# A change to a kernel

A Trainium2 kernel in Tile for eight cores. Each change is traced through the code before it is run; then its result is given, and at the end why.

## The inputs

From the reference program:

~~~python
kernel_name = 'mk_xattn_ffn_d1_seqx_r4_4917d7'
~~~

The reference program's inputs, by name, type and shape, before any split over the cores:

~~~text
x: bfloat16 [16, 256, 256]
ctx_768: bfloat16 [16, 256, 192]
L0_xattn_w_q: bfloat16 [256, 1024]
L0_xattn_w_k: bfloat16 [192, 1024]
L0_xattn_w_v: bfloat16 [192, 1024]
L0_xattn_w_o: bfloat16 [1024, 256]
L0_xattn_b_o: bfloat16 [256]
L0_ffn_router_w: bfloat16 [256, 8]
L0_ffn_router_b: bfloat16 [8]
L0_ffn_w1: bfloat16 [8, 256, 1024]
L0_ffn_b1: bfloat16 [8, 1024]
L0_ffn_w2: bfloat16 [8, 1024, 256]
L0_ffn_b2: bfloat16 [8, 256]
~~~

## The kernel

This version passes the check below.

~~~python
import concourse.bass as bass
from concourse import mybir
from concourse.alu_op_type import AluOpType as A
from concourse.bass import IndirectOffsetOnAxis
AF = mybir.ActivationFunctionType
AX = mybir.AxisListType
BF = mybir.dt.bfloat16
F32 = mybir.dt.float32
U32 = mybir.dt.uint32
CORES = ("core_a", "core_b", "hbm")
NT = 4
NSL = 5
ROW = 136
EPS = 1e-5
BIG = 65536.0
EXT = 272
CR = 1.5 * 2.0 ** 30
def input_shard_spec():
    return {
        "x": (CORES, None, None),
        "ctx_768": (CORES, None, None),
        "L0_ffn_w1": (CORES, None, None),
        "L0_ffn_b1": (CORES, None),
        "L0_ffn_w2": (CORES, None, None),
        "L0_ffn_b2": (CORES, None),
    }
def kernel(tc, ins, outs):
    nc = tc.nc
    out = outs[0]
    V, S, P, T = nc.vector, nc.scalar, nc.gpsimd, nc.tensor
    with (
        tc.sbuf_pool(name="const", bufs=1) as cp,
        tc.sbuf_pool(name="work", bufs=2) as wp,
        tc.sbuf_pool(name="prob", bufs=4) as pp,
        tc.psum_pool(name="ps_s", bufs=2) as ps_s,
        tc.psum_pool(name="ps_o", bufs=1) as ps_o,
        tc.psum_pool(name="ps_m", bufs=2) as ps_m,
        tc.tile_pool(name="dram", bufs=1, space=bass.MemoryType.DRAM) as dp,
    ):
        pid = V.partition_id()
        def load(eng, name, shape, src, dt=BF):
            t = cp.tile(shape, dt, name=name)
            eng.dma_start(out=t[:], in_=src)
            return t
        x_src = ins["x"].rearrange("b (t p) d -> p b t d", p=128)
        c_src = ins["ctx_768"].rearrange("b (t p) d -> p b t d", p=128)
        wk_src = ins["L0_xattn_w_k"].rearrange("(k p) n -> p k n", p=96)
        wv_src = ins["L0_xattn_w_v"].rearrange("(k p) n -> p k n", p=96)
        wq_src = ins["L0_xattn_w_q"].rearrange("(k p) n -> p k n", p=128)
        xt = [cp.tile([128, 2, 256], BF, name=f"xt{b}") for b in range(2)]
        ctx = [cp.tile([128, 2, 192], BF, name=f"ctx{b}") for b in range(2)]
        wk, wv, wq = [], [], []
        nc.sync.dma_start(out=xt[0][:], in_=x_src[:, 0])
        nc.scalar.dma_start(out=ctx[0][:], in_=c_src[:, 0])
        sl = [slice(h * 512, (h + 1) * 512) for h in range(2)]
        wk.append(load(nc.sync, "wk0", [96, 2, 512], wk_src[:, :, sl[0]]))
        wv.append(load(nc.scalar, "wv0", [96, 2, 512], wv_src[:, :, sl[0]]))
        wq.append(load(nc.sync, "wq0", [128, 2, 512], wq_src[:, :, sl[0]]))
        nc.sync.dma_start(out=xt[1][:], in_=x_src[:, 1])
        wv.append(load(nc.sync, "wv1", [96, 2, 512], wv_src[:, :, sl[1]]))
        nc.sync.dma_start(out=ctx[1][:], in_=c_src[:, 1])
        wk.append(load(nc.sync, "wk1", [96, 2, 512], wk_src[:, :, sl[1]]))
        wq.append(load(nc.sync, "wq1", [128, 2, 512], wq_src[:, :, sl[1]]))
        S.preload_act_table_set("natural_log_exp_and_others")
        epst = cp.tile([128, 1], F32, name="epst")
        V.memset(epst[:], EPS)
        mhalf = cp.tile([128, 1], F32, name="mhalf")
        P.memset(mhalf[:], -0.5)
        onesb = cp.tile([128, 128], BF, name="onesb")
        V.memset(onesb[:], 1.0)
        ident = cp.tile([128, 128], BF, name="ident")
        P.affine_select(out=ident[:], in_=onesb[:], pattern=[[-1, 128]], compare_op=A.is_equal,
                        fill=0.0, base=0, channel_multiplier=1)
        bo = load(nc.sync, "bo", [128, 256], ins["L0_xattn_b_o"][None, :].broadcast_to([128, 256]))
        rw = cp.tile([128, 2, 9], BF, name="rw")
        P.memset(rw[:, :, 8:9], 1.0)
        nc.sync.dma_start(out=rw[:, :, 0:8], in_=ins["L0_ffn_router_w"].rearrange("(k p) n -> p k n", p=128))
        boc = load(nc.sync, "boc", [128, 2], ins["L0_xattn_b_o"].rearrange("(k p) -> p k", p=128))
        rb = load(nc.sync, "rb", [128, 8], ins["L0_ffn_router_b"][None, :].broadcast_to([128, 8]))
        wo = cp.tile([128, 8, EXT], BF, name="wo")
        nc.sync.dma_start(out=wo[:, :, 0:256], in_=ins["L0_xattn_w_o"].rearrange("(k p) n -> p k n", p=128))
        bocb = cp.tile([128, 2, 128], BF, name="bocb")
        P.tensor_copy(bocb[:], boc[:, :, None].broadcast_to([128, 2, 128]))
        b1 = load(nc.sync, "b1", [128, 8], ins["L0_ffn_b1"].rearrange("o (m p) -> p (o m)", p=128))
        b2 = load(nc.sync, "b2", [1, 256], ins["L0_ffn_b2"][:, :])
        w1 = load(nc.sync, "w1", [128, 2, 1024], ins["L0_ffn_w1"].rearrange("o (k p) n -> p (o k) n", p=128))
        w2 = load(nc.sync, "w2", [128, 8, 256], ins["L0_ffn_w2"].rearrange("o (k p) n -> p (o k) n", p=128))
        def konst(name, shape, dt, pattern, base, cm):
            t = cp.tile(shape, dt, name=name)
            P.iota(t[:], pattern=pattern, base=base, channel_multiplier=cm, allow_small_or_imprecise_dtypes=True)
            return t
        mones = cp.tile([128, 128], BF, name="mones")
        P.memset(mones[:], -1.0)
        ntri = cp.tile([128, 128], BF, name="ntri")
        P.affine_select(out=ntri[:], in_=mones[:], pattern=[[-1, 128]], compare_op=A.is_gt,
                        fill=0.0, base=0, channel_multiplier=1)
        P.affine_select(out=ntri[:], in_=ntri[:], pattern=[[-1, 128]], compare_op=A.not_equal,
                        fill=-BIG, base=0, channel_multiplier=1)
        iota1 = konst("iota1", [128, 128, 8], BF, [[1, 128], [0, 8]], 1, 0)
        iotac = konst("iotac", [128, NSL], F32, [[128, NSL]], int(CR), 0)
        kinds = cp.tile([128, 32, 2], F32, name="kinds")
        for b in range(2):
            P.iota(kinds[:].rearrange("p (r b j) k -> p r b j k", b=2, j=2)[:, :, b, :, 0], pattern=[[256, 8], [128, 2]],
                   base=b * 2048 - 8192, channel_multiplier=0, allow_small_or_imprecise_dtypes=True)
        P.iota(kinds[:, :, 1], pattern=[[0, 32]], base=0, channel_multiplier=1, allow_small_or_imprecise_dtypes=True)
        ones32 = cp.tile([128, 32], F32, name="ones32")
        P.memset(ones32[:], 1.0)
        xs = cp.tile([128, NSL, ROW], F32, name="xs")
        P.memset(xs[:], 0.0)
        Yb = dp.tile([4096, 256], BF, name="Yb")
        b1f = cp.tile([128, 8], F32, name="b1f")
        P.tensor_copy(b1f[:], b1[:])
        xb = cp.tile([128, NT, EXT], F32, name="xb")
        def late():
            P.memset(xb[:, :, 264:EXT], 0.0)
            for b in range(2):
                P.tensor_tensor(xb[:, 2 * b:2 * b + 2, 0:256], xt[b][:], bo[:, None, :].broadcast_to([128, 2, 256]), A.add)
        def late_zero():
            zero = cp.tile([128, 2048], BF, name="zero")
            P.memset(zero[:], 0.0)
            for i in range(4):
                nc.gpsimd.dma_start(out=Yb[i * 1024:(i + 1) * 1024, :].rearrange("(p f) d -> p (f d)", p=128), in_=zero[:])
        rs1 = []
        def ln_stats(src, js, nm):
            n = len(js)
            st = cp.tile([128, n, 6], F32, name="st" + nm)
            mv = cp.tile([128, n, 2], F32, name="mv" + nm)
            for i, j in enumerate(js):
                V.bn_stats(st[:, i, :], src[:, j, 0:256])
            for i, j in enumerate(js):
                V.bn_aggr(mv[:, i, :], st[:, i, :])
            rs = cp.tile([128, n], F32, name="rs" + nm)
            if nm in ("x0", "r1"):
                lv = cp.tile([128, n], F32, name="lv" + nm)
                S.activation(lv[:], mv[:, :, 1], AF.Ln, bias=epst[:])
                S.activation(rs[:], lv[:], AF.Exp, scale=-0.5)
            else:
                P.tensor_tensor(rs[:], mv[:, :, 1], epst[:].broadcast_to([128, n]), A.add)
                last = P.tensor_tensor(rs[:], rs[:], mhalf[:].broadcast_to([128, n]), A.pow)
                if nm == "x1":
                    rs1.append(last.ins)
            return mv, rs
        cT = [cp.tile([96, 2, 256], BF, name=f"cT{b}") for b in range(2)]
        xT = [cp.tile([128, 2, 256], BF, name=f"xT{b}") for b in range(2)]
        def ctx_T(b):
            pc = ps_m.tile([128, 2, 256], BF, name="pc", tag="m")
            for k in range(2):
                for j in range(2):
                    T.transpose(pc[0:96, k, j * 128:(j + 1) * 128], ctx[b][:, j, k * 96:(k + 1) * 96], ident[:])
            (S.copy if b == 0 else V.tensor_copy)(cT[b][:], pc[0:96])
        def norm_x(b, st):
            mv, rs = st
            xh = cp.tile([128, 2, 256], BF, name=f"xh{b}")
            for j in range(2):
                V.tensor_scalar(xh[:, j, :], xt[b][:, j, :], mv[:, j, 0:1], rs[:, j:j + 1], A.subtract, A.mult)
            return xh
        def x_T(b, xh):
            pc = ps_m.tile([128, 2, 256], BF, name="pc", tag="m")
            for k in range(2):
                for j in range(2):
                    T.transpose(pc[:, k, j * 128:(j + 1) * 128], xh[:, j, k * 128:(k + 1) * 128], ident[:])
            V.tensor_copy(xT[b][:], pc[:])
        vv = cp.tile([128, NT, 1024], BF, name="vv")
        aT = cp.tile([128, 8, 512], BF, name="aT")
        ls = cp.tile([128, 16, 256], F32, name="ls")
        def warm(n):
            ps = ps_s.tile([128, 2, 2, 256], F32, name="ps", tag="s")
            for _ in range(n):
                T.matmul(ps[:, 0, 0, 0:128], onesb[:], onesb[:], start=True, stop=True)
        def proj0(w, inT, nm):
            pk = ps_s.tile([128, 2, 2, 256], F32, name="p0" + nm, tag="s")
            ts = []
            for hp in range(2):
                for k in range(2):
                    T.matmul(pk[:, hp, 0, :], w[0][:, k, hp * 128:(hp + 1) * 128], inT[:, k, :], start=(k == 0), stop=(k == 1))
            for hp in range(2):
                t = cp.tile([128, 256], BF, name=f"{nm}{hp}")
                (V.tensor_copy if nm == "q0" and hp == 0 else S.copy)(t[:], pk[:, hp, 0, :])
                ts.append(t[:])
            return ts
        def proj_qk(b, hp):
            h, c = hp // 4, slice((hp % 4) * 128, (hp % 4 + 1) * 128)
            pk = ps_m.tile([128, 2, 256], F32, name="pk", tag="m")
            for k in range(2):
                T.matmul(pk[:, 0, :], wk[h][:, k, c], cT[b][:, k, :], start=(k == 0), stop=(k == 1))
            for k in range(2):
                T.matmul(pk[:, 1, :], wq[h][:, k, c], xT[b][:, k, :], start=(k == 0), stop=(k == 1))
            kq = pp.tile([128, 2, 256], BF, name="kq")
            V.tensor_copy(kq[:], pk[:])
            return kq[:, 0, :], kq[:, 1, :]
        def proj_v(j, h):
            pv = ps_o.tile([128, 512], F32, name="pv", tag="o0")
            t = slice((j % 2) * 128, (j % 2 + 1) * 128)
            for k in range(2):
                T.matmul(pv[:], cT[j // 2][:, k, t], wv[h][:, k, :], start=(k == 0), stop=(k == 1))
            return lambda eng: eng(vv[:, j, h * 512:(h + 1) * 512], pv[:])
        def scores(kq):
            ps = ps_s.tile([128, 2, 2, 256], F32, name="ps", tag="s")
            for kt in range(2):
                for h in range(2):
                    r = slice(h * 64, (h + 1) * 64)
                    T.matmul(ps[:, h, kt, :], kq[0][r, kt * 128:(kt + 1) * 128], kq[1][r, :], start=True, stop=True)
            pT = pp.tile([128, 2, 2, 256], BF, name="pT")
            S.activation(pT[:].rearrange("p a b c -> p (a b c)"), ps[:].rearrange("p a b c -> p (a b c)"), AF.Exp, scale=0.125)
            return pT
        def attnv(s, pTs):
            b, hp0 = divmod(2 * s, 8)
            su = ps_o.tile([128, 2, 256], F32, name="su", tag="o0")
            av = ps_o.tile([128, 2, 256], F32, name="av", tag="o1")
            for i in range(2):
                for kt in range(2):
                    for h in range(2):
                        T.matmul(su[h * 64:(h + 1) * 64, i, :], onesb[:, 0:64], pTs[i][:, h, kt, :],
                                 start=(kt == 0), stop=(kt == 1))
            for i in range(2):
                for kt in range(2):
                    for h in range(2):
                        c = (2 * (hp0 + i) + h) * 64
                        T.matmul(av[h * 64:(h + 1) * 64, i, :], vv[:, 2 * b + kt, c:c + 64], pTs[i][:, h, kt, :],
                                 start=(kt == 0), stop=(kt == 1))
            l = ls[:, 2 * s:2 * s + 2, :]
            S.activation(l, su[:], AF.Ln)
            rc = wp.tile([128, 2, 256], F32, name="rc")
            S.activation(rc[:], l, AF.Exp, scale=-1.0)
            return lambda: V.tensor_tensor(aT[:, hp0:hp0 + 2, b * 256:(b + 1) * 256], av[:], rc[:], A.mult)
        x2 = cp.tile([128, NT, EXT], F32, name="x2")
        hx = cp.tile([128, NT, ROW], F32, name="hx")
        csn = cp.tile([128, 8], F32, name="csn")
        woT = cp.tile([128, 2, 1024], BF, name="woT")
        def wo_T(k):
            pc = ps_m.tile([128, 1024], BF, name="pc", tag="m")
            for hp in range(8):
                T.transpose(pc[:, hp * 128:(hp + 1) * 128], wo[:, hp, k * 128:(k + 1) * 128], ident[:])
            V.tensor_copy(woT[:, k, :], pc[:])
        def xraw_T(b):
            pc = ps_m.tile([128, 2, 256], BF, name="pc", tag="m")
            for k in range(2):
                for j in range(2):
                    T.transpose(pc[:, k, j * 128:(j + 1) * 128], xt[b][:, j, k * 128:(k + 1) * 128], ident[:])
            xr = cp.tile([128, 2, 256], BF, name=f"xr{b}")
            S.copy(xr[:], pc[:])
            return xr
        def router_weights(xrs):
            pb = ps_m.tile([128, 13, 9], F32, name="pb", tag="m")
            for hp in range(8):
                for k in range(2):
                    T.matmul(pb[:, hp, :], woT[:, k, hp * 128:(hp + 1) * 128], rw[:, k, :], start=(k == 0), stop=(k == 1))
            for k in range(2):
                T.matmul(pb[:, 8, :], onesb[:], rw[:, k, :], start=(k == 0), stop=(k == 1))
            for j in range(NT):
                for k in range(2):
                    T.matmul(pb[:, 9 + j, :], xrs[j // 2][:, k, (j % 2) * 128:(j % 2 + 1) * 128], rw[:, k, :], start=(k == 0), stop=False)
                for k in range(2):
                    T.matmul(pb[:, 9 + j, :], bocb[:, k, :], rw[:, k, :], start=False, stop=(k == 1))
            G = cp.tile([128, 13, 9], F32, name="G")
            V.tensor_copy(G[:], pb[:])
            P.tensor_scalar(csn[:], G[:, 8, 0:8], -1.0 / 256, None, A.mult)
            w8 = cp.tile([128, 13, 8], F32, name="w8")
            P.tensor_tensor(w8[:], G[:, :, 8:9].broadcast_to([128, 13, 8]), csn[:, None, :].broadcast_to([128, 13, 8]), A.mult)
            P.tensor_tensor(w8[:], w8[:], G[:, :, 0:8], A.add)
            P.tensor_copy(wo[:, :, 256:264], w8[:, 0:8, :])
            P.tensor_tensor(wo[:, :, 264:272], w8[:, 0:8, :], wo[:, :, 256:264], A.subtract)
            P.tensor_copy(xb[:, :, 256:264], w8[:, 9:13, :])
        def w_o(j, hps=range(8), pw=None):
            if pw is None:
                pw = ps_m.tile([128, EXT], F32, name="pw", tag="m")
            for hp in hps:
                T.matmul(pw[:], aT[:, hp, j * 128:(j + 1) * 128], wo[:, hp, :], start=(hp == 0), stop=(hp == 7))
            if hps[-1] == 7:
                V.tensor_tensor(x2[:, j, :], pw[:], xb[:, j, :], A.add)
            return pw
        sel = cp.tile([128, 8, NT], BF, name="sel")
        lgs = {}
        def select(b):
            js = (2 * b, 2 * b + 1)
            mv, rs = ln_stats(x2, js, f"r{b}")
            lg = cp.tile([128, 2, 8], F32, name=f"lg{b}")
            mx = cp.tile([128, 2, 8], F32, name=f"mx{b}")
            V.tensor_tensor(lg[:], x2[:, 2 * b:2 * b + 2, 256:264], x2[:, 2 * b:2 * b + 2, 264:272], A.add)
            for i in range(2):
                V.scalar_tensor_tensor(lg[:, i, :], lg[:, i, :], rs[:, i:i + 1], rb[:], A.mult, A.add)
            for i in range(2):
                V.max(mx[:, i, :], lg[:, i, :])
            V.tensor_tensor(sel[:, :, 2 * b:2 * b + 2].rearrange("p e j -> p j e"), lg[:], mx[:, :, 1:2].broadcast_to([128, 2, 8]), A.is_ge)
            lgs[b] = mv, rs, lg, mx
        def gates(b):
            mv, rs, lg, mx = lgs[b]
            dl = cp.tile([128, 2, 8], F32, name=f"dl{b}")
            V.tensor_tensor(dl[:], lg[:], mx[:, :, 0:1].broadcast_to([128, 2, 8]), A.subtract)
            ex = cp.tile([128, 2, 8], F32, name=f"ex{b}")
            last_exp = S.activation(ex[:], dl[:], AF.Exp)
            for i in range(2):
                (V if b else P).tensor_scalar(hx[:, 2 * b + i, 0:128].bitcast(BF), x2[:, 2 * b + i, 0:256], mv[:, i, 0:1], rs[:, i:i + 1], A.subtract, A.mult)
            sm = cp.tile([128, 2], F32, name=f"sm{b}")
            V.reduce_sum(sm[:], ex[:], axis=AX.X)
            rc4 = cp.tile([128, 2], F32, name=f"rc4{b}")
            V.reciprocal(rc4[:], sm[:])
            for i in range(2):
                V.tensor_scalar(hx[:, 2 * b + i, 128:136], ex[:, i, :], rc4[:, i:i + 1], None, A.mult)
            return last_exp
        X = dp.tile([4096, ROW], F32, name="X")
        M = cp.tile([128, 8, NT], BF, name="M")
        Yr = [cp.tile([128, 8, 2, 256], BF, name=f"Yr{b}") for b in range(2)]
        fin = [cp.tile([128, 2, 256], BF, name=f"fin{b}") for b in range(2)]
        every = [cp.tile([128, 8, 2, 256], BF, name=f"every{b}") for b in range(2)]
        shared = [t[:] for t in (M, X, *Yr, *every)]
        with tc.collective(replica_groups=[list(range(8))], shared_outs=shared, sems=8) as cc:
            def dispatch(b):
                n = cc.remote_dma_broadcast_einops(X[b * 2048:(b + 1) * 2048, :], hx[:, 2 * b:2 * b + 2, :], remote_sem=cc.sems[2 + b],
                                                   repeat="R p j f -> S (R j p) f")
                cc.wait_inc(cc.sems[2 + b], n, acquire=[X[:]])
            vjobs = [(1, 0), (0, 1), (1, 1), (2, 0), (3, 0), (2, 1), (3, 1), ()]
            ET = mybir.EngineType
            with tc.manual_schedule(engines={ET.PE, ET.Activation, ET.DVE}):
                warm(20)
                xh = norm_x(0, ln_stats(xt[0], range(2), "x0"))
                ctx_T(0)
                warm(6)
                x_T(0, xh)
                k0 = proj0(wk, cT[0], "k0")
                kqs = list(zip(k0, proj0(wq, xT[0], "q0")))
                proj_v(0, 0)(V.tensor_copy)
                pTs, xrs, pws, mult = {}, [], None, {}
                for s in range(8):
                    pTs[s] = [scores(kq) for kq in kqs]
                    if s > 1:
                        mult[s - 2]()
                    if vjobs[s]:
                        proj_v(*vjobs[s])(V.tensor_copy)
                    if s < 7:
                        b, hp = divmod(2 * s + 2, 8)
                        kqs = [proj_qk(b, hp), proj_qk(b, hp + 1)]
                    if s > 0:
                        mult[s - 1] = attnv(s - 1, pTs[s - 1])
                    if s == 0:
                        st = ln_stats(xt[1], range(2), "x1")
                    if s == 1:
                        ctx_T(1)
                        xh = norm_x(1, st)
                    if s == 2:
                        x_T(1, xh)
                    if s == 3:
                        with tc.issue_after(rs1[0]):
                            late()
                            late_zero()
                    if s in (3, 4):
                        wo_T(s - 3)
                        xrs.append(xraw_T(s - 3))
                    if s == 5:
                        router_weights(xrs)
                    if s == 6:
                        w_o(0)
                        w_o(1)
                    if s == 7:
                        select(0)
                        pws = [w_o(j, range(4)) for j in (2, 3)]
                        mult[6]()
                mult[7] = attnv(7, pTs[7])
                for j in (2, 3):
                    w_o(j, range(4, 6), pws[j - 2])
                mult[7]()
                for j in (2, 3):
                    w_o(j, range(6, 8), pws[j - 2])
                gates(0)
                select(1)
                n = cc.remote_dma_broadcast_einops(M[:], sel[:], remote_sem=cc.sems[0], rearrange="R p S j -> S p R j")
                cc.wait_inc(cc.sems[0], n, acquire=[M[:]])
                dispatch(0)
                last_exp = gates(1)
                dispatch(1)
            with tc.issue_after(last_exp.ins):
                S.preload_act_table(AF.Gelu)
            pp1 = ps_o.tile([128, 2, 32], F32, name="pp1", tag="o0")
            T.matmul(pp1[:, 1, :], onesb[:], M[:], start=True, stop=True)
            T.matmul(pp1[:, 0, :], ntri[:], M[:], start=True, stop=True)
            sc = cp.tile([128, 32], F32, name="sc")
            V.tensor_tensor_scan(sc[:], ones32[:], pp1[:, 1], 0.0, A.mult, A.add)
            w = cp.tile([128, 32], F32, name="w")
            V.tensor_tensor(w[:], sc[:], pp1[:, 0], A.add)
            t = cp.tile([128, 32], F32, name="t")
            V.tensor_scalar(t[:], w[:], BIG - 64.5, CR, A.add, A.add)
            t2 = cp.tile([128, 32], F32, name="t2")
            V.tensor_scalar(t2[:], t[:], CR, BIG, A.subtract, A.subtract)
            bb = cp.tile([128, 32], BF, name="bb")
            V.tensor_tensor(bb[:], w[:], t2[:], A.subtract)
            oha = cp.tile([128, 32, NSL], F32, name="oha")
            V.tensor_tensor(oha[:], t[:, :, None].broadcast_to([128, 32, NSL]), iotac[:, None, :].broadcast_to([128, 32, NSL]), A.is_equal)
            rhs = cp.tile([128, 32, 2, NSL], BF, name="rhs")
            for k in range(2):
                P.tensor_tensor(rhs[:, :, k, :], oha[:], kinds[:, :, k:k + 1].broadcast_to([128, 32, NSL]), A.mult)
            pi = ps_o.tile([128, 2, NSL], F32, name="pi", tag="o1")
            for q in range(4):
                ohb = cp.tile([128, 128, 8], BF, name=f"ohb{q}")
                V.tensor_tensor(ohb[:], iota1[:], bb[:, None, 8 * q:8 * q + 8].broadcast_to([128, 128, 8]), A.is_equal)
                for g in range(8):
                    T.matmul(pi[:], ohb[:, :, g], rhs[:, 8 * q + g], start=(q + g == 0), stop=(q + g == 10))
            r5 = cp.tile([128, 2, NSL], F32, name="r5")
            V.tensor_copy(r5[:], pi[:])
            idx = cp.tile([128, NSL], U32, name="idx")
            V.scalar_tensor_tensor(idx[:], r5[:, 0, :], 8192.0, r5[:, 1, :], A.add, A.add)
            for a in range(NSL):
                P.indirect_dma_start(out=xs[:, a, :], out_offset=None, in_=X[:, :],
                                     in_offset=IndirectOffsetOnAxis(ap=idx[:, a:a + 1], axis=0),
                                     bounds_check=4095, oob_is_err=False)
            xsT = cp.tile([128, 2, 640], BF, name="xsT")
            gate = cp.tile([128, NSL, 1], F32, name="gate")
            for a in range(NSL):
                pc = ps_m.tile([128, 2, 128], BF, name="pcs", tag="m")
                for k in range(2):
                    T.transpose(pc[:, k, :], xs[:, a, k * 64:(k + 1) * 64].bitcast(BF), ident[:])
                V.tensor_copy(xsT[:, :, a * 128:(a + 1) * 128], pc[:])
                V.tensor_copy(gate[:, a, :], xs[:, a, bass.ds(pid + 128, 1)])
            hT = cp.tile([128, 8, 640], BF, name="hT")
            ys = cp.tile([128, NSL, 256], BF, name="ys")
            for lo_, hi_ in ((0, 256), (256, 640)):
                for m in range(8):
                    ph = ps_s.tile([128, 512], F32, name="ph", tag="s")
                    for k in range(2):
                        T.matmul(ph[:, 0:hi_ - lo_], w1[:, k, m * 128:(m + 1) * 128], xsT[:, k, lo_:hi_], start=(k == 0), stop=(k == 1))
                    S.activation(hT[:, m, lo_:hi_], ph[:, 0:hi_ - lo_], AF.Gelu, bias=b1f[:, m:m + 1])
                for a in range(lo_ // 128, hi_ // 128):
                    py = ps_o.tile([128, 256], F32, name="py", tag=f"o{a % 2}")
                    T.matmul(py[:], onesb[0:1, :], b2[:], start=True, stop=False)
                    for m in range(8):
                        T.matmul(py[:], hT[:, m, a * 128:(a + 1) * 128], w2[:, m, :], start=False, stop=(m == 7))
                    V.tensor_scalar(ys[:, a, :], py[:], gate[:, a, :], None, A.mult)
                    st = P.indirect_dma_start(out=Yb[:, :], out_offset=IndirectOffsetOnAxis(ap=idx[:, a:a + 1], axis=0),
                                              in_=ys[:, a, :], in_offset=None, bounds_check=4095, oob_is_err=False)
                    if a > 0:
                        tc.declare_no_dep(st.ins, group="scatter", reason="the scatters write different rows")
                    tc.add_to_no_dep_group("scatter", st.ins)
            ns = [cc.remote_dma_broadcast_einops(Yr[b][:], Yb[b * 2048:(b + 1) * 2048, :], remote_sem=cc.sems[4 + b],
                                                 rearrange="R (S j p) f -> S p R j f", sizes={"j": 2, "p": 128}) for b in range(2)]
            for b in range(2):
                cc.wait_inc(cc.sems[4 + b], ns[b], acquire=[Yr[b][:]])
                pf = ps_m.tile([128, 512], F32, name="pf", tag="m")
                for r in range(8):
                    T.matmul(pf[:], ident[:], Yr[b][:, r].rearrange("p a b -> p (a b)"), start=(r == 0), stop=(r == 7))
                V.tensor_tensor(fin[b][:], pf[:].rearrange("p (a b) -> p a b", a=2), x2[:, 2 * b:2 * b + 2, 0:256], A.add)
                n = cc.remote_dma_broadcast_einops(every[b][:], fin[b][:], remote_sem=cc.sems[6 + b], repeat="R p j f -> S p R j f")
                cc.wait_inc(cc.sems[6 + b], n, acquire=[every[b][:]])
                for j in range(2):
                    (nc.sync if j == 0 else nc.scalar).dma_start(
                        out=out[:, :, :].rearrange("(r b) (j p) f -> b j p r f", b=2, p=128)[b, j], in_=every[b][:, :, j, :])
~~~

## The check

Each version is built for the chip and then run in the instruction-level simulator with its race detector on. The run must end, and the outputs must be finite and agree with the reference within bounds. A version can fail by a data race, a semaphore race, a deadlock, NaN or inf, wrong values, a read of memory that it has not written, or a refusal by the build. The simulator fills memory that was never written with NaN and refuses most reads of bytes that still belong to an earlier tile. Tile gives a tile its slot at its first write; tiles of one tag take their slots in the order in which the code first writes them, while other ready work may be reordered; a deadlock over slots is found when the kernel is built. The race detector takes semaphore waits and drains, with what follows from them, as order. Queue order serves between TensorE's matmuls and transposes, except in the row-tile case below; on another engine it does not order a compute instruction's write after an earlier compute instruction's read, whatever the distance. It also counts as data races, when nothing orders them, two engines on one PSUM bank and 32-partition quadrant, reads included; two matmuls from different row tiles of one tiling mode into one bank and quadrant; and two Pool instructions in which different Q7 cores both read or both write the same 16 partitions, the cores being counted from each operand's start partition. A wait on an engine's compute instruction covers its earlier compute instructions. Most reads of SBUF or PSUM bytes last written under another tensor's name are refused, padding included.

## Change 1, to the kernel above

~~~diff
--- before.py
+++ after.py
@@ -13,6 +13,7 @@
 ROW = 136
 EPS = 1e-5
 BIG = 65536.0
+LIMIT = 1e15
 EXT = 272
 CR = 1.5 * 2.0 ** 30
 def input_shard_spec():
@@ -32,6 +33,7 @@
         tc.sbuf_pool(name="const", bufs=1) as cp,
         tc.sbuf_pool(name="work", bufs=2) as wp,
         tc.sbuf_pool(name="prob", bufs=4) as pp,
+        tc.sbuf_pool(name="safe", bufs=1) as sp,
         tc.psum_pool(name="ps_s", bufs=2) as ps_s,
         tc.psum_pool(name="ps_o", bufs=1) as ps_o,
         tc.psum_pool(name="ps_m", bufs=2) as ps_m,
@@ -120,18 +122,22 @@
             P.memset(zero[:], 0.0)
             for i in range(4):
                 nc.gpsimd.dma_start(out=Yb[i * 1024:(i + 1) * 1024, :].rearrange("(p f) d -> p (f d)", p=128), in_=zero[:])
-        rs1 = []
+        rs1, tiles = [], {}
+        def kept(nm, shape):
+            if nm not in tiles:
+                tiles[nm] = cp.tile(shape, F32, name=nm)
+            return tiles[nm]
         def ln_stats(src, js, nm):
             n = len(js)
-            st = cp.tile([128, n, 6], F32, name="st" + nm)
-            mv = cp.tile([128, n, 2], F32, name="mv" + nm)
+            st = kept("st" + nm, [128, n, 6])
+            mv = kept("mv" + nm, [128, n, 2])
             for i, j in enumerate(js):
                 V.bn_stats(st[:, i, :], src[:, j, 0:256])
             for i, j in enumerate(js):
                 V.bn_aggr(mv[:, i, :], st[:, i, :])
-            rs = cp.tile([128, n], F32, name="rs" + nm)
+            rs = kept("rs" + nm, [128, n])
             if nm in ("x0", "r1"):
-                lv = cp.tile([128, n], F32, name="lv" + nm)
+                lv = kept("lv" + nm, [128, n])
                 S.activation(lv[:], mv[:, :, 1], AF.Ln, bias=epst[:])
                 S.activation(rs[:], lv[:], AF.Exp, scale=-0.5)
             else:
@@ -178,14 +184,14 @@
                 (V.tensor_copy if nm == "q0" and hp == 0 else S.copy)(t[:], pk[:, hp, 0, :])
                 ts.append(t[:])
             return ts
-        def proj_qk(b, hp):
+        def proj_qk(b, hp, pool=pp):
             h, c = hp // 4, slice((hp % 4) * 128, (hp % 4 + 1) * 128)
             pk = ps_m.tile([128, 2, 256], F32, name="pk", tag="m")
             for k in range(2):
                 T.matmul(pk[:, 0, :], wk[h][:, k, c], cT[b][:, k, :], start=(k == 0), stop=(k == 1))
             for k in range(2):
                 T.matmul(pk[:, 1, :], wq[h][:, k, c], xT[b][:, k, :], start=(k == 0), stop=(k == 1))
-            kq = pp.tile([128, 2, 256], BF, name="kq")
+            kq = pool.tile([128, 2, 256], BF, name="kq")
             V.tensor_copy(kq[:], pk[:])
             return kq[:, 0, :], kq[:, 1, :]
         def proj_v(j, h):
@@ -194,14 +200,16 @@
             for k in range(2):
                 T.matmul(pv[:], cT[j // 2][:, k, t], wv[h][:, k, :], start=(k == 0), stop=(k == 1))
             return lambda eng: eng(vv[:, j, h * 512:(h + 1) * 512], pv[:])
-        def scores(kq):
+        acc = cp.tile([128, 2, 12], F32, name="acc")
+        def scores(i, kq):
             ps = ps_s.tile([128, 2, 2, 256], F32, name="ps", tag="s")
             for kt in range(2):
                 for h in range(2):
                     r = slice(h * 64, (h + 1) * 64)
                     T.matmul(ps[:, h, kt, :], kq[0][r, kt * 128:(kt + 1) * 128], kq[1][r, :], start=True, stop=True)
             pT = pp.tile([128, 2, 2, 256], BF, name="pT")
-            S.activation(pT[:].rearrange("p a b c -> p (a b c)"), ps[:].rearrange("p a b c -> p (a b c)"), AF.Exp, scale=0.125)
+            S.activation(pT[:].rearrange("p a b c -> p (a b c)"), ps[:].rearrange("p a b c -> p (a b c)"), AF.Exp, scale=0.125,
+                         accum_out=acc[:, i // 8, i % 8:i % 8 + 1])
             return pT
         def attnv(s, pTs):
             b, hp0 = divmod(2 * s, 8)
@@ -221,8 +229,47 @@
             l = ls[:, 2 * s:2 * s + 2, :]
             S.activation(l, su[:], AF.Ln)
             rc = wp.tile([128, 2, 256], F32, name="rc")
-            S.activation(rc[:], l, AF.Exp, scale=-1.0)
+            S.activation(rc[:], l, AF.Exp, scale=-1.0, accum_out=acc[:, b, 8 + s % 4:9 + s % 4])
             return lambda: V.tensor_tensor(aT[:, hp0:hp0 + 2, b * 256:(b + 1) * 256], av[:], rc[:], A.mult)
+        def unsafe(b):
+            ok = cp.tile([128, 12], BF, name=f"ok{b}")
+            V.tensor_scalar(ok[:], acc[:, b, :], LIMIT, None, A.is_lt)
+            pk = ps_m.tile([128, 12], F32, name="pk", tag="m")
+            T.matmul(pk[0:1, :], onesb[:, 0:1], ok[:], start=True, stop=True)
+            cnt = cp.tile([1, 1], mybir.dt.int32, name=f"cnt{b}")
+            cf = cp.tile([1, 1], F32, name=f"cf{b}")
+            V.reduce_sum(cf[:], pk[0:1, :], axis=AX.X)
+            V.tensor_copy(cnt[:], cf[:])
+            return nc.values_load(cnt[0:1, 0:1], min_val=0, max_val=128 * 12) != 128 * 12
+        def safe_attention(b):
+            for hp in range(8):
+                kq = proj_qk(b, hp, sp)
+                for h in range(2):
+                    r = slice(h * 64, (h + 1) * 64)
+                    ps = ps_m.tile([128, 2, 256], F32, name="pss", tag="m")
+                    for qt in range(2):
+                        T.matmul(ps[:, qt, :], kq[1][r, qt * 128:(qt + 1) * 128], kq[0][r, :], start=True, stop=True)
+                    nm = sp.tile([128, 2], F32, name="nm")
+                    V.reduce_max(nm[:], ps[:], axis=AX.X)
+                    V.tensor_scalar(nm[:], nm[:], -0.125, None, A.mult)
+                    p = sp.tile([128, 2, 256], BF, name="psafe")
+                    sm = sp.tile([128, 2], F32, name="smsafe")
+                    for qt in range(2):
+                        S.activation(p[:, qt, :], ps[:, qt, :], AF.Exp, scale=0.125, bias=nm[:, qt:qt + 1], accum_out=sm[:, qt:qt + 1])
+                    V.reciprocal(sm[:], sm[:])
+                    for qt in range(2):
+                        V.tensor_scalar(p[:, qt, :], p[:, qt, :], sm[:, qt:qt + 1], None, A.mult)
+                    pt = ps_m.tile([128, 2, 256], BF, name="ptsafe", tag="m")
+                    for kt in range(2):
+                        for qt in range(2):
+                            T.transpose(pt[:, kt, qt * 128:(qt + 1) * 128], p[:, qt, kt * 128:(kt + 1) * 128], ident[:])
+                    pts = sp.tile([128, 2, 256], BF, name="ptss")
+                    V.tensor_copy(pts[:], pt[:])
+                    av = ps_m.tile([128, 256], F32, name="avsafe", tag="m")
+                    for kt in range(2):
+                        c = (2 * hp + h) * 64
+                        T.matmul(av[r, :], vv[:, 2 * b + kt, c:c + 64], pts[:, kt, :], start=(kt == 0), stop=(kt == 1))
+                    V.tensor_copy(aT[r, hp, b * 256:(b + 1) * 256], av[r, :])
         x2 = cp.tile([128, NT, EXT], F32, name="x2")
         hx = cp.tile([128, NT, ROW], F32, name="hx")
         csn = cp.tile([128, 8], F32, name="csn")
@@ -274,8 +321,7 @@
         def select(b):
             js = (2 * b, 2 * b + 1)
             mv, rs = ln_stats(x2, js, f"r{b}")
-            lg = cp.tile([128, 2, 8], F32, name=f"lg{b}")
-            mx = cp.tile([128, 2, 8], F32, name=f"mx{b}")
+            lg, mx = kept(f"lg{b}", [128, 2, 8]), kept(f"mx{b}", [128, 2, 8])
             V.tensor_tensor(lg[:], x2[:, 2 * b:2 * b + 2, 256:264], x2[:, 2 * b:2 * b + 2, 264:272], A.add)
             for i in range(2):
                 V.scalar_tensor_tensor(lg[:, i, :], lg[:, i, :], rs[:, i:i + 1], rb[:], A.mult, A.add)
@@ -322,7 +368,7 @@
                 proj_v(0, 0)(V.tensor_copy)
                 pTs, xrs, pws, mult = {}, [], None, {}
                 for s in range(8):
-                    pTs[s] = [scores(kq) for kq in kqs]
+                    pTs[s] = [scores(2 * s + i, kq) for i, kq in enumerate(kqs)]
                     if s > 1:
                         mult[s - 2]()
                     if vjobs[s]:
@@ -349,6 +395,8 @@
                     if s == 5:
                         router_weights(xrs)
                     if s == 6:
+                        with tc.If(unsafe(0), preferred_fallthrough_block=False):
+                            safe_attention(0)
                         w_o(0)
                         w_o(1)
                     if s == 7:
@@ -363,6 +411,11 @@
                     w_o(j, range(6, 8), pws[j - 2])
                 gates(0)
                 select(1)
+                with tc.If(unsafe(1), preferred_fallthrough_block=False):
+                    safe_attention(1)
+                    for j in (2, 3):
+                        w_o(j)
+                    select(1)
                 n = cc.remote_dma_broadcast_einops(M[:], sel[:], remote_sem=cc.sems[0], rearrange="R p S j -> S p R j")
                 cc.wait_inc(cc.sems[0], n, acquire=[M[:]])
                 dispatch(0)
~~~

### Trace

1. The hunks, in order.
   - `LIMIT = 1e15` is a constant.
   - Pool `sp`, SBUF, `bufs=1`.
   - `kept(...)` caches const tiles by name; `ln_stats` takes `st`, `mv`, `rs`, `lv` from it.
   - `proj_qk` takes a `pool`.
   - `acc` [128,2,12] F32; `scores(i, kq)` and the Exp of `attnv` write one column each through `accum_out`.
   - `unsafe(b)`: `ok`, a PSUM `pk` of tag "m", `cf`, `cnt`, then a register load.
   - `safe_attention(b)`: PSUM tag "m", tiles of `sp`, writes `aT`.
   - `select` takes `lg`, `mx` from `kept`.
   - The loop passes `2 * s + i`.
   - An `If` at s=6 before `w_o(0)`, and another after `select(1)`, with `w_o` and `select` inside.

2. Columns of `acc`. `scores` writes `acc[:, i // 8, i % 8]`: s=0 gives i=0,1 in row 0; s=3 gives 6,7 in row 0; s=4 gives 8,9, so row 1 columns 0,1; s=7 gives row 1 columns 6,7. `attnv(s)` writes `acc[:, b, 8 + s % 4]`: s=0 column 8, s=3 column 11, s=4 row 1 column 8, s=7 row 1 column 11. Is any column unwritten when `unsafe(0)` reads row 0? `attnv(3)` is called in trip s=4, before s=6. For row 1, `attnv(7)` is called after the loop and `unsafe(1)` follows `select(1)`. All 24 columns are written by ScalarE under the name `acc`, and the VectorE read is a traced dependency.

3. Legality of the accumulator output. The Trainium skill's page on activation tables says the accumulator output sums fp32 results along the free dimension. 1024 elements for `pT` and 512 for `rc` give one fp32 per partition, the shape of the slice. The bf16 main output does not narrow it.

4. `unsafe`. `ok` is 1.0 where `acc` is below 1e15; inf and NaN give 0. The matmul has K=128, M=1, N=12 with `start=True`, output `pk[0:1, :]`, partition 0 in one bank. Each column holds 128 in the safe case. `reduce_sum` on [1,12] gives 1536.0 in F32, exact; the copy to int32 gives 1536, equal to `128 * 12` and within `max_val`. One PSUM input per VectorE instruction holds. `cnt` is in SBUF and written before the load. `ok0`, `ok1`, `cnt0`, `cnt1` have distinct names, so each bufs=1 slot is used once.

5. Which way does the branch go? A sum of 1024 exponentials of ordinary scaled scores stays far under 1e15, and so does the sum of 512 reciprocals. Both `If` bodies are then skipped, and the old data path is unchanged. The bodies must still build and be right.

6. Slots of tag "m" (`bufs=2`, one bank each) at the first `If`. The tiles before it in trip 6 are two `pk` of `proj_qk`, both copied out by VectorE. `pws` is opened only in s=7. So is a slot held over the `If`? No "m" tile remains live. Inside, per `hp`: `pk`, then per head `pss`, `ptsafe`, `avsafe`. `pss` ends with two Exp reads, `ptsafe` with the copy to `pts`, `avsafe` with the copy to `aT`. At most one is live with its successor, so two slots suffice. At the second `If`, `w_o(j, range(6, 8), ...)` has added both `pws` into `x2`, so they are free as well.

7. Tiles held over the first `If`. `mult[5]` comes from `attnv(5)` in trip 6 and is called in trip 7, so `av` (tag o1), `rc`, the two `kq` for s=7 and `pTs[6]` live across it. The branch uses neither o0, o1, nor tag "s", and `proj_qk(b, hp, sp)` takes `kq` from `sp`, not from the four slots of `pp`. No slot wait inside can depend on code after the branch.

8. `sp` with one slot per tag. `kq` of hp=1 is written after the score matmuls of hp=0, h=1. `nm`, `psafe`, `smsafe`, `ptss` of h=1 come after the last reads of h=0 in code order: Exp reads `nm`, the transposes read `p`, the `avsafe` matmuls read `pts`. Each release is in earlier code, so no cycle appears.

9. Arithmetic of the safe path. `ps[q, qt, k]` is lhsT = Q columns, rhs = K. Maxima over k give [128,2]; `nm` is -max/8; Exp uses scale 0.125 and this bias; `sm` has two columns, both written. Transposing p gives [k, q] in BF16 output with BF16 input, 128-wide pairs. `av[r, :]` sums over kt with V columns `(2 * hp + h) * 64`, as in `attnv`. For b=0, `vv[:, 0:2]` is complete by s=2; for b=1, (3,1) is done in s=6. The copy `aT[r]` starts at partition 0 or 64 on both sides.

10. PSUM rules. The two `pss` matmuls of one h share a row tile (64 rows) and write different columns of one bank. h=1 has another row tile, with a later allocation separated by VectorE and ScalarE reads that Tile waits on. `pss` is 2 KiB, a whole bank and no more. `av` rows outside `r` are never read.

11. Rewritten tiles in the second body. `w_o(j)` restarts with `start=(hp == 0)` and stores `x2 = pw + xb`, not a second addition. `select(1)` rewrites `str1`, `mvr1`, `rsr1`, `lvr1`, `lg1`, `mx1`, `sel`. Would a second `cp.tile` of the same name wait on a slot that `gates(1)` still needs? `kept` returns the first tile, so no second tile is made, and `lgs[1]` names the same tiles. `sel` is sent only after the branch.

12. Control flow. The bodies hold only TensorE, ScalarE and VectorE work; no remote DMA or `wait_inc` lies inside, so cores taking different branches still meet the same semaphore counts. `rs1[0]` with its `issue_after` is wholly before the first `If`; `last_exp` and its follower are after the second. Pool's late work at s=3 waits only on earlier work.

13. Space. `sp` adds roughly 3.2 KiB and the const tiles a few hundred bytes. The largest tiles (`ls`, `Yr`, `every`, `hT`, `vv`, `aT`) and the rest come to about 175 KiB, well under 208.

14. Weighing. No fault is established. The riskiest access is the use of shared tiles inside an `If` while `av`, `kq` and `pT` live across it; `proj_qk(b, hp, sp)` and the confinement to tag "m" close it. What remains is the builder's handling of a branch inside a manual schedule and a collective, which the printed lines do not decide. The forecast is a pass.

Verdict before the run: it passes the check (chance of passing: 77 in 100).

### Result

The version passed the check.

## Why change 1 passed

A near version deadlocked:

~~~text
concourse.bass_interp.DeadlockException: Deadlock detected!
Tile kq_784 (needed by I-778, BassTileConditionalBlock from kernel.py::394) is waiting for a slot of tag 'kq' (without tag= or offset=, a tile's tag is its name) of pool 'prob' (bufs=4); only 2 of that tag's slots are held (by kq_726, kq_733), but this control-flow block can't start until as many are free as its body uses.
If the tiles on a line above must be live at the same time, raise bufs= for their tag or give some of them another tag.
Core 0, ins I-1220, InstMatmult from kernel.py::310 deadlocked waiting for instruction I-809, InstTensorCopy from kernel.py::267 to complete in instruction I-1220
[cut]
~~~

From that version to this one (the hunks that bear on the fault; 2 others are left out):

~~~diff
--- before.py
+++ after.py
@@ -34,4 +34,5 @@
         tc.sbuf_pool(name="work", bufs=2) as wp,
         tc.sbuf_pool(name="prob", bufs=4) as pp,
+        tc.sbuf_pool(name="safe", bufs=1) as sp,
         tc.psum_pool(name="ps_s", bufs=2) as ps_s,
         tc.psum_pool(name="ps_o", bufs=1) as ps_o,
@@ -180,5 +185,5 @@
                 ts.append(t[:])
             return ts
-        def proj_qk(b, hp):
+        def proj_qk(b, hp, pool=pp):
             h, c = hp // 4, slice((hp % 4) * 128, (hp % 4 + 1) * 128)
             pk = ps_m.tile([128, 2, 256], F32, name="pk", tag="m")
@@ -187,5 +192,5 @@
             for k in range(2):
                 T.matmul(pk[:, 1, :], wq[h][:, k, c], xT[b][:, k, :], start=(k == 0), stop=(k == 1))
-            kq = pp.tile([128, 2, 256], BF, name="kq")
+            kq = pool.tile([128, 2, 256], BF, name="kq")
             V.tensor_copy(kq[:], pk[:])
             return kq[:, 0, :], kq[:, 1, :]
@@ -239,15 +244,15 @@
         def safe_attention(b):
             for hp in range(8):
-                kq = proj_qk(b, hp)
+                kq = proj_qk(b, hp, sp)
                 for h in range(2):
                     r = slice(h * 64, (h + 1) * 64)
-                    ps = ps_s.tile([128, 2, 256], F32, name="pss", tag="s")
+                    ps = ps_m.tile([128, 2, 256], F32, name="pss", tag="m")
                     for qt in range(2):
                         T.matmul(ps[:, qt, :], kq[1][r, qt * 128:(qt + 1) * 128], kq[0][r, :], start=True, stop=True)
-                    nm = wp.tile([128, 2], F32, name="nm")
+                    nm = sp.tile([128, 2], F32, name="nm")
                     V.reduce_max(nm[:], ps[:], axis=AX.X)
                     V.tensor_scalar(nm[:], nm[:], -0.125, None, A.mult)
-                    p = wp.tile([128, 2, 256], BF, name="psafe")
-                    sm = wp.tile([128, 2], F32, name="smsafe")
+                    p = sp.tile([128, 2, 256], BF, name="psafe")
+                    sm = sp.tile([128, 2], F32, name="smsafe")
                     for qt in range(2):
                         S.activation(p[:, qt, :], ps[:, qt, :], AF.Exp, scale=0.125, bias=nm[:, qt:qt + 1], accum_out=sm[:, qt:qt + 1])
@@ -255,11 +260,11 @@
                     for qt in range(2):
                         V.tensor_scalar(p[:, qt, :], p[:, qt, :], sm[:, qt:qt + 1], None, A.mult)
-                    pt = ps_o.tile([128, 2, 256], BF, name="ptsafe", tag="o0")
+                    pt = ps_m.tile([128, 2, 256], BF, name="ptsafe", tag="m")
                     for kt in range(2):
                         for qt in range(2):
                             T.transpose(pt[:, kt, qt * 128:(qt + 1) * 128], p[:, qt, kt * 128:(kt + 1) * 128], ident[:])
-                    pts = wp.tile([128, 2, 256], BF, name="ptss")
+                    pts = sp.tile([128, 2, 256], BF, name="ptss")
                     V.tensor_copy(pts[:], pt[:])
-                    av = ps_o.tile([128, 256], F32, name="avsafe", tag="o1")
+                    av = ps_m.tile([128, 256], F32, name="avsafe", tag="m")
                     for kt in range(2):
                         c = (2 * hp + h) * 64
~~~

The riskiest place is the first `If`, at s=6. There `kqs` already holds the two `kq` tiles for s=7, and the matmuls that read them come only after the branch.

The near version's message states the deciding rule: a control-flow block "can't start until as many are free as its body uses". Its body took eight `kq` tiles from pool `prob` through `proj_qk(b, hp)`, so it needs more than the two slots that were free. `kq_726` and `kq_733` held two, and their release lay behind the block. The named tile `kq_784` therefore never got a slot. That it fails although the branch is not taken follows from the rule, since the block reserves before it starts.

`kq = proj_qk(b, hp, sp)` with `kq = pool.tile(...)` moves the body's tiles to pool `safe`, which nothing outside the two bodies uses.

The same rule would likely have met `avsafe` in tag "o1" (`bufs=1`), because the `av` of `attnv(5)` waits for `mult[5]()` in s=7 (not run). Tag "m" avoids this: at both branches every earlier "m" tile has its last reader in earlier code, so both slots can become free.

A simulator pass leaves the chip unproven.

The trace in hindsight. The forecast was right. Step 7 decided it: the s=7 `kq` pair and the `av` of `attnv(5)` live across the branch, and the body takes no slot of their tags in their pools. Step 6 did the same for tag "m", but its count is false: "The tiles before it in trip 6 are two `pk` of `proj_qk`". There are three, since `unsafe(0)` also takes a `pk` of tag "m"; `reduce_sum` reads it before the branch, so the conclusion stands. Step 6's "two slots suffice" and step 8 test reuse inside the body; the block's stricter rule, slots free at its start, was not stated. The result settles step 14's doubt that a branch inside the manual schedule and the collective builds.

To carry over. When a conditional block is added to a Tile kernel, check for each pool tag whose slots its body takes that the tiles held for readers placed after the block leave enough slots of that tag free, since the block starts only when as many of them are free as its body takes, even for a branch that is never taken.
